# A change to a kernel

A Trainium2 kernel in raw Bass for eight cores. Each change is traced through the code before it is run; then its result is given, and at the end why.

## The inputs

From the reference program:

~~~python
kernel_name = 'mk_seq_postln_d1_jaxref_1024_5a8452'
~~~

The reference program's inputs, by name, type and shape, before any split over the cores:

~~~text
L0_attn_x: float32 [8, 4096, 1024]
L0_attn_Wq: float32 [1024, 1024]
L0_attn_Wk: float32 [1024, 1024]
L0_attn_Wv: float32 [1024, 2048]
L0_attn_Wg: float32 [1024, 2048]
L0_attn_gk_w1: float32 [1024, 16]
L0_attn_gk_w2: float32 [16, 1024]
L0_attn_gk_b2: float32 [1024]
L0_attn_g_norm_w: float32 [512]
L0_attn_Wo: float32 [2048, 1024]
L0_ffn_W_r: float32 [1024, 1024]
L0_ffn_W_k: float32 [1024, 1024]
L0_ffn_W_v: float32 [1024, 1024]
L0_ffn_mu_r: float32 [1024]
L0_ffn_mu_k: float32 [1024]
~~~

## The kernel

This version passes the check below. Parts that the changes do not touch are left out, as marked.

~~~python
import numpy as np
from contextlib import ExitStack
import concourse.bass as bass
import concourse.mybir as mybir
from concourse.bass_utils import run_bass_kernel_spmd
F32 = mybir.dt.float32
BF16 = mybir.dt.bfloat16
AF = mybir.ActivationFunctionType
ALU = mybir.AluOpType
L = 4096
D = 1024
T = 256
NT = L // T
EPS = 1e-5
LN16 = np.float32(np.log(16.0))
S116 = np.float32(1.0 / 16.0)
INV_D = float(1.0 / D)
def build_program():
# ... lines 19 to 23 left out
    wg_d = dt("wg", [4, 128, 4096], F32, kind="ExternalInput")
    wq_d = dt("wq", [2, 128, 4096], F32, kind="ExternalInput")
# ... lines 26 to 38 left out
    out_d = dt("out", [L, D], F32, kind="ExternalOutput")
    o_d = dt("o_scr", [L, 2048], BF16)
    wob_d = dt("wo_scr", [16, 128, 1024], BF16)
    wrb_d = dt("wr_scr", [128, 8192], BF16)
    wkb_d = dt("wk_scr", [128, 8192], BF16)
    wvb_d = dt("wv_scr", [128, 8192], BF16)
    with ExitStack() as ES:
        def sem(name):
            return ES.enter_context(nc.semaphore(name))
        def sems(name, n):
            return [sem(f"{name}{k}") for k in range(n)]
# ... lines 50 to 53 left out
        mhalf = ES.enter_context(nc.sbuf_tensor("mhalf", [128, 2], F32))
        with ExitStack() as P1:
            def sb(name, cols, dt_, rows=128):
                return P1.enter_context(nc.sbuf_tensor(name, [rows, cols], dt_))
            WV = sb("WV", 16384, BF16)
            WQ = sb("WQ", 8192, BF16)
            WK = sb("WK", 8192, BF16)
            WG = sb("WG", 16384, BF16)
# ... lines 62 to 76 stand in the diff
            mask3 = sb("mask3_s", 384, BF16)
            gw1 = sb("gw1_s", 256, BF16)
            gw2 = sb("gw2_s", 1024, BF16)
            z1b = sb("z1b", 256, BF16)
            zb = sb("zb", 1, F32)
# ... lines 82 to 85 left out
        with ExitStack() as P2:
            def sb2(name, cols, dt_):
                return P2.enter_context(nc.sbuf_tensor(name, [128, cols], dt_))
            WO = sb2("WO", 16384, BF16)
            WR2 = sb2("WR2", 8192, BF16)
            WK2 = sb2("WK2", 8192, BF16)
            WV2 = sb2("WV2", 8192, BF16)
# ... lines 93 to 97 left out
            ln2 = sb2("ln2", 16, F32)
# ... lines 99 to 103 left out
            KA = sb2("KA", 2048, BF16)
            RK = sb2("RK", 1024, F32)
            SI = sb2("SI", 2048, F32)
# ... lines 107 to 113 stand in the diff
        s_init = sem("s_init")
        s_wsl, s_wsm, s_wss, s_wcv = sem("s_wsl"), sem("s_wsm"), sem("s_wss"), sem("s_wcv")
        s_z1, s_z, s_vp, s_gp, s_qp, s_kp = sem("s_z1"), sem("s_z"), sem("s_vp"), sem("s_gp"), sem("s_qp"), sem("s_kp")
        s_a, s_o, s_kt, s_st = sem("s_a"), sem("s_o"), sem("s_kt"), sem("s_st")
        s_z1b, s_ez, s_ln, s_cum, s_em, s_eac, s_ep = (
            sem("s_z1b"), sem("s_ez"), sem("s_ln"), sem("s_cum"), sem("s_em"), sem("s_eac"), sem("s_ep"))
        s_va, s_vd, s_sg, s_qe, s_ke, s_kd = sem("s_va"), sem("s_vd"), sem("s_sg"), sem("s_qe"), sem("s_ke"), sem("s_kd")
        s_pm, s_sq, s_rl, s_rr, s_og, s_ktc, s_su, s_sb = (
            sem("s_pm"), sem("s_sq"), sem("s_rl"), sem("s_rr"), sem("s_og"), sem("s_ktc"), sem("s_su"), sem("s_sb"))
        s_kst = sems("s_kst", 2)
        s_os = [sems("s_osa", 4), sems("s_osb", 4)]
        s_w2, s_ot, s_xb = sems("s_w2", 4), sems("s_ot", 2), sems("s_xb", 2)
        s_wo, s_wr, s_wkp, s_wvp, s_yt = sem("s_wo"), sem("s_wr"), sem("s_wkp"), sem("s_wvp"), sems("s_yt", 2)
        s_u, s_sq1, s_l1, s_p1, s_y, s_yb, s_cy = (
            sem("s_u"), sem("s_sq1"), sem("s_l1"), sem("s_p1"), sem("s_y"), sem("s_yb"), sem("s_cy"))
        s_d, s_xr, s_xk, s_si, s_rk, s_ka = sem("s_d"), sem("s_xr"), sem("s_xk"), sem("s_si"), sem("s_rk"), sem("s_ka")
        s_m, s_ad, s_sq2, s_l2, s_p2, s_ou = sem("s_m"), sem("s_ad"), sem("s_sq2"), sem("s_l2"), sem("s_p2"), sem("s_ou")
        s_out = sems("s_out", 2)
        block = ES.enter_context(nc.Block())
        def wait(E, s, v):
            if v > 0:
                E.wait_ge(s, v)
# ... lines 136 to 144 stand in the diff
                names = ["A0", "A1", "o0", "o1", "o2", "o3"]
            for nm in names:
                YSLOT[(j, nm)] = len(YSLOT) % 2
        def py(j, nm):
            return PY[YSLOT[(j, nm)]]
        def tensor_program(E):
            def tok_major(ps, w, xt, tb, half):
                for ng in range(2):
                    blk = half * 2 + ng
                    for kc in range(8):
                        mm = E.matmul(ps[:, ng * 512:(ng + 1) * 512],
# ... lines 156 to 159 left out
            def block_major(ps, w, xt, blk):
                for tb in range(2):
                    for kc in range(8):
                        mm = E.matmul(ps[:, tb * 512:(tb + 1) * 512],
# ... lines 164 to 167 left out
            def key_major(ps, w, sw, xt, half, first):
                if first:
                    E.wait_ge(sw[half], 16)
                for m4 in range(4):
                    for kc in range(8):
                        mm = E.matmul(ps[:, m4 * 256:(m4 + 1) * 256],
# ... lines 174 to 176 left out
            def scores(j, s, hp):
                ps = py(j, f"A{hp}")
                E.wait_ge(s_qe, 2 * s + hp + 1)
                E.wait_ge(s_ke, 2 * s + hp + 1)
                for h2 in range(2):
                    for kc2 in range(2):
                        c = (hp * 4 + h2 * 2 + kc2) * 256
                        E.matmul(ps[:, h2 * 512:h2 * 512 + 256], KT[:, c:c + 128], QT[:, c:c + 256],
                                 start=(kc2 == 0), stop=(kc2 == 1))
                    for kc2 in range(2):
                        c = (hp * 4 + h2 * 2 + kc2) * 256
                        mm = E.matmul(ps[:, h2 * 512 + 256:h2 * 512 + 384], KT[:, c + 128:c + 256],
                                      QT[:, c + 128:c + 256], start=False, stop=(kc2 == 1),
                                      skip_group_check=True)
                mm.then_inc(s_a, 1)
            def chunk_out(j, s, h):
# ... lines 193 to 197 left out
                for tb in range(2):
# ... lines 199 to 203 left out
                    for sk in range(tb + 1):
                        bi = tb + sk
                        mm = E.matmul(ps[:, tb * 512:(tb + 1) * 512],
# ... lines 207 to 210 left out
            def key_transposes(hp):
                ps = py(1, f"kt{hp}")
                E.wait_ge(s_kd, hp + 1)
                for c4 in range(4):
                    for sk in range(2):
                        c = (hp * 4 + c4) * 256 + sk * 128
                        mm = E.matmul(ps[:, c4 * 256 + sk * 128:c4 * 256 + sk * 128 + 128], KD[:, c:c + 128],
                                      ident[:, :], start=True, stop=True)
                mm.then_inc(s_kt, 1)
            def state(j, s, h):
                ps = py(j, f"st{h}")
# ... lines 222 to 226 left out
                for kc2 in range(2):
                    for sk in range(2):
                        mm = E.matmul(ps[:, kc2 * 512:(kc2 + 1) * 512],
# ... lines 230 to 233 left out
            def low_rank(j):
                xt = XT[j % 2]
                E.wait_ge(s_xt[j % 2], 16 * (j // 2 + 1))
                for kc in range(8):
                    g = 32 * (kc % 4)
                    mm = E.matmul(py(j, "gk")[g:g + 32, 0:256], gw1[:, kc * 32:(kc + 1) * 32],
                                  xt[:, kc * 256:(kc + 1) * 256], start=(kc < 4), stop=(kc >= 4))
                mm.then_inc(s_z1, 1)
            def gate_logits(ps, half):
                for m4 in range(4):
                    m = half * 4 + m4
                    mm = E.matmul(ps[:, m4 * 256:(m4 + 1) * 256], gw2[:, m * 128:(m + 1) * 128],
                                  z1b[:, :], start=True, stop=True)
                mm.then_inc(s_z, 1)
            def v_unit(j, n):
                return tok_major(PX[n % 2], WV, XT[j % 2], n % 2, n // 2).then_inc(s_vp, 1)
            def g_unit(j, n):
                return tok_major(PX[n % 2], WG, XT[j % 2], n % 2, n // 2).then_inc(s_gp, 1)
# ... lines 252 to 258 stand in the diff
                    E.wait_ge((s_vd, s_va)[t], b)
                block_major(PX[t], WV, XT[t], b).then_inc(s_vp, 1)
            def g_block(t, b):
                block_major(PX[t], WG, XT[t], b).then_inc(s_gp, 1)
# ... lines 263 to 272 left out
            E.wait_ge(s_z1b, 1)
            gate_logits(py(0, "Z0"), 0)
            gate_logits(py(0, "Z1"), 1)
            v_block(1, 1)
            E.wait_ge(s_wv[2], 16)
            v_block(0, 2)
            v_block(1, 2)
# ... lines 280 to 346 stand in the diff
                    E.wait_ge(s_og, 6)
                else:
                    E.wait_ge(s_su, 8 * (s - 1) + 6)
                low_rank(j)
                if j == 2:
                    E.wait_ge(s_og, 8)
                else:
# ... lines 354 to 366 stand in the diff
                scores(j, s, 1)
                chunk_out(j, s, 0)
                E.wait_ge(s_vd, 2 * j + 1)
                gate_logits(PX[0], 1)
                E.wait_ge(s_ez, 2 * j + 1)
                v_unit(j, 1)
                E.wait_ge(s_pm, 2 * s + 2)
# ... lines 374 to 382 left out
                for n in range(4):
# ... lines 384 to 390 left out
                    if n == 0:
                        E.wait_ge(s_og, 8 * s + 6)
                    elif n == 1:
                        E.wait_ge(s_og, 8 * s + 8)
                    else:
                        E.wait_ge(s_su, 8 * s + 2 * (n - 1))
                    state(j, s, n)
                for half in range(2):
# ... lines 399 to 404 stand in the diff
                    for kc in range(16):
                        mm = E.matmul(ps[:, ng * 512:(ng + 1) * 512],
                                      OT[i % 2][:, kc * 256 + tb * 128:kc * 256 + tb * 128 + 128],
                                      WO[:, kc * 1024 + ng * 512:kc * 1024 + ng * 512 + 512],
                                      start=(kc == 0), stop=(kc == 15))
                mm.then_inc(s_wo, 1)
            s = NT - 1
            E.wait_ge(s_su, 8 * s - 2)
            scores(NT, s, 0)
            E.wait_ge(s_su, 8 * s)
            scores(NT, s, 1)
# ... lines 416 to 441 stand in the diff
                        E.wait_ge(s_si, 2 * (i - 1) + tb + 1)
                    ps = PR[tb]
                    for ng in range(2):
                        for kc in range(8):
                            mm = E.matmul(ps[:, ng * 512:(ng + 1) * 512],
                                          XR[:, kc * 256 + tb * 128:kc * 256 + tb * 128 + 128],
# ... lines 448 to 456 stand in the diff
                    else:
                        E.wait_ge(s_m, 2 * (i - 1) + half + 1)
                    ps = PR[2 + half]
                    for m4 in range(4):
                        m = half * 4 + m4
                        for kc in range(8):
                            mm = E.matmul(ps[:, m4 * 256:(m4 + 1) * 256],
# ... lines 464 to 486 stand in the diff
                E.copy(V[j % 2][:, 2048 + (n // 2) * 1024:2048 + (n // 2) * 1024 + 1024],
                       PX[1][:, :]).then_inc(s_va, 1)
            def v_block_copy(b):
                E.wait_ge(s_vp, 2 * b + 2)
                E.copy(V[1][:, :].rearrange("p (a c) -> p a c", a=2)[:, :, b * 512:(b + 1) * 512],
                       PX[1][:, :].rearrange("p (a c) -> p a c", a=2)).then_inc(s_va, 1)
            def norm(j, s, h):
                ps = py(j, f"o{h}")
                E.wait_ge(s_o, 4 * s + h + 1)
                for tb in range(2):
                    wait(E, s_sq, 8 * s + 2 * h + tb - 1)
                    E.activation(SQJ[:, tb * 512:(tb + 1) * 512], ps[:, tb * 512:(tb + 1) * 512], AF.Square,
                                 accum_out=ssq[:, 2 * h + tb:2 * h + tb + 1]).then_inc(s_sq, 1)
                E.wait_ge(s_sq, 8 * s + 2 * h + 2)
                E.activation(rln[:, 2 * h:2 * h + 2], ssq[:, 2 * h:2 * h + 2], AF.Ln,
                             scale=np.float32(1.0 / 512.0), bias=np.float32(EPS)).then_inc(s_rl, 1)
                E.wait_ge(s_rl, 4 * s + h + 1)
                E.activation(rms[:, 2 * h:2 * h + 2], rln[:, 2 * h:2 * h + 2], AF.Exp,
                             scale=np.float32(-0.5)).then_inc(s_rr, 1)
# ... lines 506 to 530 left out
            def gates(j):
                for n in range(4):
                    E.wait_ge(s_gp, 4 * j + n + 1)
                    if n % 2 == 0:
                        E.wait_ge(s_os[j % 2][n], 16 * (j // 2))
                        E.wait_ge(s_os[j % 2][n + 1], 16 * (j // 2))
                    E.activation(SG[j % 2][:, (n % 2) * 2048 + (n // 2) * 1024:(n % 2) * 2048 + (n // 2) * 1024 + 1024],
                                 PX[n % 2][:, :], AF.Silu).then_inc(s_sg, 1)
            def gate_block(t, b):
# ... lines 540 to 545 stand in the diff
            logits_exp(0, py(0, "Z0"), 0)
            logits_exp(0, py(0, "Z1"), 1)
            logits_ln(0)
            v_block_copy(1)
            v_block_copy(2)
# ... lines 551 to 576 stand in the diff
                logits_exp(j, PX[1], 0)
                norm(j, s, 0)
                logits_exp(j, PX[0], 1)
                logits_ln(j)
                wait(E, s_st, 4 * s)
                v_copy(j, 1, 4 * j + 2)
                norm(j, s, 1)
                norm(j, s, 2)
                decay_q(j)
                v_copy(j, 3, 4 * j + 4)
# ... lines 587 to 594 stand in the diff
                wait(E, s_sq1, 2 * (i - 1) + tb + 1)
                E.activation(SJ[:, tb * 1024:(tb + 1) * 1024], U[i % 3][:, tb * 1024:(tb + 1) * 1024], AF.Square,
                             accum_out=ln1[:, 2 + tb:3 + tb]).then_inc(s_sq1, 1)
            def y_cast(i):
                if i > 0:
                    E.wait_ge(s_yt[(i - 1) % 2], 32 * ((i - 1) // 2 + 1))
                for tb in range(2):
# ... lines 602 to 611 stand in the diff
                wait(E, s_m, 2 * i)
                for tb in range(2):
                    E.wait_ge(s_wr, 2 * i + tb + 1)
                    E.activation(SI[:, tb * 1024:(tb + 1) * 1024], PR[tb][:, :],
                                 AF.Sigmoid).then_inc(s_si, 1)
                wait(E, s_wvp, 2 * i)
# ... lines 618 to 627 left out
                for tb in range(2):
                    E.wait_ge(s_ad, 2 * i + tb + 1)
                    E.wait_ge(s_sq1, 2 * min(i + 2, NT - 1) + tb + 1)
                    wait(E, s_sq2, 2 * (i - 1) + tb + 1)
                    E.activation(SJ[:, tb * 1024:(tb + 1) * 1024], W[i % 2][:, tb * 1024:(tb + 1) * 1024], AF.Square,
                                 accum_out=ln2[:, 2 + tb:3 + tb]).then_inc(s_sq2, 1)
        def vector_program(E):
            E.memset(zb[:, :], 0.0).then_inc(s_init, 1)
# ... lines 636 to 642 stand in the diff
            E.tensor_tensor(gw2[64:65, :], F1[64:65, 0:1024], gw2[64:65, :], ALU.subtract).then_inc(s_init, 2)
            def v_copy(j, n, k):
                E.wait_ge(s_vp, k)
                E.tensor_copy(V[j % 2][:, (n // 2) * 1024:(n // 2) * 1024 + 1024], PX[0][:, :]).then_inc(s_vd, 1)
# ... lines 647 to 650 left out
            def masked(j, s, hp):
                E.wait_ge(s_a, 2 * s + hp + 1)
                E.tensor_tensor(PM[:, hp * 768:(hp + 1) * 768].rearrange("p (a b) -> p a b", a=2),
                                py(j, f"A{hp}")[:, :].rearrange("p (a b) -> p a b", a=2)[:, :, 0:384],
                                mask3[:, :].unsqueeze(1).broadcast_to([128, 2, 384]),
                                ALU.mult).then_inc(s_pm, 1)
            def gated(j, s, h):
                ps = py(j, f"o{h}")
                E.wait_ge(s_rr, 4 * s + h + 1)
                for tb in range(2):
                    g = SG[s % 2][:, tb * 2048 + h * 512:tb * 2048 + (h + 1) * 512]
                    E.scalar_tensor_tensor(g, ps[:, tb * 512:(tb + 1) * 512], rms[:, 2 * h + tb:2 * h + tb + 1], g,
                                           ALU.mult, ALU.mult).then_inc(s_og, 1)
            def sums(j):
                E.wait_ge(s_ln, j + 1)
                for kc in range(8):
                    ins = E.tensor_tensor_scan(F1[:, kc * 256:(kc + 1) * 256], F1[:, kc * 256:(kc + 1) * 256],
                                               F1[:, kc * 256:(kc + 1) * 256], 0.0, ALU.add, ALU.bypass)
                ins.then_inc(s_cum, 1)
            def update(j, s, h):
                E.wait_ge(s_st, 4 * s + h + 1)
                for kc2 in range(2):
                    c = 2 * h + kc2
                    E.scalar_tensor_tensor(S[:, c * 512:(c + 1) * 512], S[:, c * 512:(c + 1) * 512],
                                           EAC[s % 2][:, c:c + 1],
                                           py(j, f"st{h}")[:, kc2 * 512:(kc2 + 1) * 512],
                                           ALU.mult, ALU.add).then_inc(s_su, 1)
                E.wait_ge(s_su, 8 * s + 2 * h + 2)
                wait(E, s_o, 4 * s + h + 1 if s > 0 else 0)
                E.tensor_copy(SB[:, h * 1024:(h + 1) * 1024], S[:, h * 1024:(h + 1) * 1024]).then_inc(s_sb, 1)
            def queries(j, half):
                sl = slice(half * 1024, (half + 1) * 1024)
                E.wait_ge(s_em, j + 1)
                E.wait_ge(s_qp, 2 * j + half + 1)
                E.tensor_tensor(QT[:, sl], PX[half][:, :], F2[:, sl], ALU.mult).then_inc(s_qe, 1)
            def queries_keys(j):
                queries(j, 0)
                queries(j, 1)
                keys(j)
            def keys(j):
                E.wait_ge(s_ep, j + 1)
# ... lines 692 to 698 stand in the diff
                    elif j > 1:
                        E.wait_ge(s_kst[half], 16 * (j - 1))
                    for c in range(half * 4, half * 4 + 4):
                        ins = E.tensor_scalar(KD[:, c * 256:(c + 1) * 256], KT[:, c * 256:(c + 1) * 256],
                                              EAC[j % 2][:, c:c + 1], None, ALU.mult)
                    ins.then_inc(s_kd, 1)
            v_block_copy(0)
            v_block_copy(1)
# ... lines 707 to 726 stand in the diff
                wait(E, s_st, 4 * s)
                v_copy(j, 0, 4 * j + 1)
                masked(j, s, 1)
                gated(j, s, 0)
# ... lines 731 to 733 left out
                gated(j, s, 2)
                gated(j, s, 3)
                for h in range(4):
                    update(j, s, h)
# ... lines 738 to 755 stand in the diff
                    E.wait_ge(s_xb[i % 2], 16 * (i // 2 + 1))
                    wait(E, s_ou, 2 * (i - 2))
                    wait(E, s_yb, 2 * i)
                E.wait_ge(s_wo, 2 * i + tb + 1)
                E.scalar_tensor_tensor(U[i % 3][:, sl], ps[:, :], 1.0, XB[i % 2][:, sl],
                                       ALU.mult, ALU.add, accum_out=ln1[:, tb:tb + 1]).then_inc(s_u, 1)
# ... lines 762 to 769 left out
            def shift(i):
# ... lines 771 to 782 left out
                for kc in range(8):
                    ins = E.scalar_tensor_tensor(XR[:, kc * 256:(kc + 1) * 256], DY[:, kc * 256:(kc + 1) * 256],
                                                 mur[:, kc:kc + 1], yt[:, kc, 15:271], ALU.mult, ALU.add)
                ins.then_inc(s_xr, 1)
                wait(E, s_wkp, 2 * i)
                for kc in range(8):
# ... lines 789 to 800 stand in the diff
                    shift(i + 1)
                if i + 2 < NT:
                    residual1(i + 2, 0, PR[0])
                    residual1(i + 2, 1, PR[1])
                    norm1(i + 2)
                w = W[i % 2]
                wait(E, s_out[i % 2], 16 * (i // 2))
                for tb in range(2):
                    sl = slice(tb * 1024, (tb + 1) * 1024)
                    E.wait_ge(s_wvp, 2 * i + tb + 1)
                    E.tensor_tensor(w[:, sl], PR[2 + tb][:, :], SI[:, sl], ALU.mult).then_inc(s_m, 1)
# ... lines 812 to 822 stand in the diff
            def load_xt(j):
                E.dma_start(out=XT[j % 2][:, :], in_=xt_d[j, :, :]).then_inc(s_xt[j % 2], 16)
# ... lines 825 to 828 left out
            load_xt(1)
            E.dma_start(out=gw1[:, :], in_=gw1_d[:, :]).then_inc(s_gw, 16)
            E.dma_start(out=gw2[:, :], in_=gw2_d[:, :]).then_inc(s_gw, 16)
# ... lines 832 to 853 stand in the diff
                E.tensor_scalar(WSB[:, :], WS[:, :], gnw[:, j % 4:j % 4 + 1], None, ALU.mult).then_inc(s_wsm, 1)
# ... lines 855 to 901 stand in the diff
                    E.wait_ge(s_os[i % 2][h], 16 * (i // 2 + 1))
                E.dma_start_transpose(out=OT[i % 2][:, :].rearrange("p (k t) -> p k t", k=16),
                                      in_=o_d[i * T:(i + 1) * T, :]).then_inc(s_ot[i % 2], 16)
            def load_x(i):
                wait(E, s_u, 2 * (i - 1))
                E.dma_start(out=XB[i % 2][:, :].rearrange("p (a d) -> p a d", a=2),
                            in_=x_d[i * T:(i + 1) * T, :].rearrange("(a p) d -> p a d", p=128)).then_inc(s_xb[i % 2], 16)
            E.wait_ge(s_wss, 16 * NT)
            E.wait_ge(s_vp, 4 * NT)
            E.dma_start(out=WO[:, :].rearrange("p (k c) -> p k c", k=16),
                        in_=wob_d[:, :, :].rearrange("k p c -> p k c")).then_inc(s_w2[0], 16)
            E.wait_ge(s_gp, 4 * NT)
            load_o(0)
            E.wait_ge(s_kp, 2 * NT)
            load_x(0)
            load_o(1)
            E.wait_ge(s_wcv, 48)
# ... lines 919 to 927 stand in the diff
                for tb in range(2):
# ... lines 929 to 941 stand in the diff
        block.gpsimd(gpsimd_program)
        block.sync(sync_program)
# ... lines 944 to 984 left out
~~~

## The check

Each version is built for the chip and then run in the instruction-level simulator with its race detector on. The run must end, and the outputs must be finite and agree with the reference within bounds. A version can fail by a data race, a semaphore race, a deadlock, NaN or inf, wrong values, a read of memory that it has not written, or a refusal by the build. The simulator fills memory that was never written with NaN and refuses most reads of bytes that still belong to an earlier tile. The race detector takes semaphore waits and drains, with what follows from them, as order. Queue order serves between TensorE's matmuls and transposes, except in the row-tile case below; on another engine it does not order a compute instruction's write after an earlier compute instruction's read, whatever the distance. It also counts as data races, when nothing orders them, two engines on one PSUM bank and 32-partition quadrant, reads included; two matmuls from different row tiles of one tiling mode into one bank and quadrant; and two Pool instructions in which different Q7 cores both read or both write the same 16 partitions, the cores being counted from each operand's start partition. A wait on an engine's compute instruction covers its earlier compute instructions. Most reads of SBUF or PSUM bytes last written under another tensor's name are refused, padding included.

## Change 1, to the kernel above

~~~diff
--- before.py
+++ after.py
@@ -62,15 +62,16 @@
             XT = [sb("XT0", 2048, BF16), sb("XT1", 2048, BF16)]
             F1 = sb("F1", 2048, F32)
             F2 = sb("F2", 2048, F32)
+            KD = sb("KD", 2048, BF16)
+            KS = sb("KS", 2048, BF16)
+            S = sb("S", 4096, F32)
+            V, SG = [None, None], [None, None]
+            V[0], SG[0] = sb("V0", 4096, BF16), sb("SG0", 4096, BF16)
             QT = sb("QT", 2048, BF16)
             KT = sb("KT", 2048, BF16)
-            KD = sb("KD", 2048, BF16)
-            KS = sb("KS", 2048, BF16)
             PM = sb("PM", 1536, BF16)
-            V = [sb("V0", 4096, BF16), sb("V1", 4096, BF16)]
-            S = sb("S", 4096, F32)
+            V[1], SG[1] = sb("V1", 4096, BF16), sb("SG1", 4096, BF16)
             SB = sb("SB", 4096, BF16)
-            SG = [sb("SG0", 4096, BF16), sb("SG1", 4096, BF16)]
             WS = sb("WS", 1024, F32)
             WSB = sb("WSB", 1024, BF16)
             SQJ = sb("SQJ", 1024, BF16)
@@ -107,7 +108,7 @@
             W = [sb2("W0", 2048, F32), sb2("W1", 2048, F32)]
         PX = [ES.enter_context(nc.psum_tensor(f"PX{k}", [128, 1024], F32)) for k in range(2)]
         PY = [ES.enter_context(nc.psum_tensor(f"PY{k}", [128, 1024], F32)) for k in range(2)]
-        PR = [PX[0], PX[1], PY[0], PY[1]]
+        PR = [PY[0], PY[1], PX[0], PX[1]]
         s_cst, s_c2, s_gw = sem("s_cst"), sem("s_c2"), sem("s_gw")
         s_wv, s_wg, s_wq, s_wk = sems("s_wv", 4), sems("s_wg", 4), sems("s_wq", 2), sems("s_wk", 2)
         s_xt = sems("s_xt", 2)
@@ -136,9 +137,9 @@
         YSLOT = {}
         for j in range(NT + 1):
             if j == 0:
-                names = ["gk", "Z0", "Z1", "A0", "A1"]
+                names = ["gk", "Z0", "Z1"]
             elif j == 1:
-                names = ["gk", "Z0", "Z1", "kt0", "kt1", "st0", "st1", "st2", "st3", "o0", "o1", "o2", "o3"]
+                names = ["gk", "Z0", "Z1", "kt0", "kt1", "st0", "st1", "st2", "st3", "A0", "A1", "o0", "o1", "o2", "o3"]
             elif j < NT:
                 names = ["gk", "A0", "A1", "o0", "o1", "o2", "o3", "st0", "st1", "st2", "st3"]
             else:
@@ -252,7 +253,6 @@
             def q_unit(j, half):
                 key_major(PX[half], WQ, s_wq, XT[j % 2], half, j == 0).then_inc(s_qp, 1)
             def k_unit(j, half):
-                E.wait_ge(s_qe, 2 * j + half + 1)
                 key_major(PX[half], WK, s_wk, XT[j % 2], half, j == 0).then_inc(s_kp, 1)
             def v_block(t, b):
                 if b > 0:
@@ -280,67 +280,63 @@
             E.wait_ge(s_wv[3], 16)
             v_block(0, 3)
             v_block(1, 3)
-            E.wait_ge(s_vd, 4)
-            q_unit(0, 0)
-            E.wait_ge(s_va, 4)
-            q_unit(0, 1)
+            for b in range(4):
+                E.wait_ge(s_wg[b], 16)
+                if b == 0:
+                    E.wait_ge(s_vd, 4)
+                else:
+                    E.wait_ge(s_sg, 2 * b - 1)
+                g_block(0, b)
+                if b == 0:
+                    E.wait_ge(s_va, 4)
+                else:
+                    E.wait_ge(s_sg, 2 * b)
+                g_block(1, b)
+            E.wait_ge(s_sg, 7)
             k_unit(0, 0)
+            E.wait_ge(s_sg, 8)
             k_unit(0, 1)
             E.wait_ge(s_ez, 1)
-            scores(0, 0, 0)
+            low_rank(1)
+            E.wait_ge(s_z1b, 2)
             E.wait_ge(s_ez, 2)
-            scores(0, 0, 1)
-            E.wait_ge(s_pm, 1)
-            low_rank(1)
-            E.wait_ge(s_cst, 32)
-            E.wait_ge(s_wg[0], 16)
-            E.wait_ge(s_ke, 1)
-            g_block(0, 0)
-            E.wait_ge(s_z1b, 2)
-            E.wait_ge(s_pm, 2)
             gate_logits(py(1, "Z0"), 0)
             gate_logits(py(1, "Z1"), 1)
-            E.wait_ge(s_ke, 2)
-            g_block(1, 0)
+            E.wait_ge(s_cst, 32)
             E.wait_ge(s_ez, 3)
             key_transposes(0)
             E.wait_ge(s_ez, 4)
             key_transposes(1)
-            E.wait_ge(s_wg[1], 16)
-            E.wait_ge(s_sg, 1)
-            g_block(0, 1)
+            E.wait_ge(s_ke, 1)
+            q_unit(0, 0)
             state(1, 0, 0)
-            E.wait_ge(s_sg, 2)
-            g_block(1, 1)
+            E.wait_ge(s_ktc, 2)
             state(1, 0, 1)
-            E.wait_ge(s_sg, 3)
-            q_unit(1, 0)
+            E.wait_ge(s_ke, 2)
+            q_unit(0, 1)
             E.wait_ge(s_su, 2)
             state(1, 0, 2)
-            E.wait_ge(s_sg, 4)
-            q_unit(1, 1)
             E.wait_ge(s_su, 4)
             state(1, 0, 3)
+            E.wait_ge(s_qe, 1)
             k_unit(1, 0)
+            E.wait_ge(s_su, 6)
+            scores(1, 0, 0)
+            E.wait_ge(s_su, 8)
+            scores(1, 0, 1)
+            E.wait_ge(s_qe, 2)
             k_unit(1, 1)
-            E.wait_ge(s_su, 6)
             chunk_out(1, 0, 0)
-            E.wait_ge(s_wg[2], 16)
+            E.wait_ge(s_pm, 2)
+            chunk_out(1, 0, 1)
             E.wait_ge(s_ke, 3)
-            g_block(0, 2)
-            E.wait_ge(s_su, 8)
-            chunk_out(1, 0, 1)
-            E.wait_ge(s_ke, 4)
-            g_block(1, 2)
-            E.wait_ge(s_wg[3], 16)
-            E.wait_ge(s_sg, 5)
-            g_block(0, 3)
+            q_unit(1, 0)
             E.wait_ge(s_og, 2)
             chunk_out(1, 0, 2)
-            E.wait_ge(s_sg, 6)
-            g_block(1, 3)
             E.wait_ge(s_og, 4)
             chunk_out(1, 0, 3)
+            E.wait_ge(s_ke, 4)
+            q_unit(1, 1)
             for j in range(2, NT):
                 s = j - 1
                 if j == 2:
@@ -354,13 +350,13 @@
                     E.wait_ge(s_su, 8 * s)
                 scores(j, s, 0)
                 if j == 2:
-                    E.wait_ge(s_sg, 7)
+                    E.wait_ge(s_qe, 3)
                 else:
                     E.wait_ge(s_ke, 2 * j - 1)
                 v_unit(j, 0)
                 E.wait_ge(s_z1b, j + 1)
                 if j == 2:
-                    E.wait_ge(s_sg, 8)
+                    E.wait_ge(s_qe, 4)
                 else:
                     E.wait_ge(s_ke, 2 * j)
                 gate_logits(PX[1], 0)
@@ -399,6 +395,7 @@
                     E.wait_ge(s_sg, 4 * j + 3 + half)
                     q_unit(j, half)
                 for half in range(2):
+                    E.wait_ge(s_qe, 2 * j + half + 1)
                     k_unit(j, half)
             def out_proj(i, tb, ps):
                 for ng in range(2):
@@ -416,26 +413,25 @@
             E.wait_ge(s_cst, 32)
             E.wait_ge(s_w2[0], 16)
             E.wait_ge(s_ot[0], 16)
-            out_proj(0, 0, PR[0])
+            out_proj(0, 0, PR[2])
             chunk_out(NT, s, 0)
             E.wait_ge(s_pm, 2 * s + 2)
             chunk_out(NT, s, 1)
-            out_proj(0, 1, PR[1])
+            out_proj(0, 1, PR[3])
             E.wait_ge(s_og, 8 * s + 2)
             chunk_out(NT, s, 2)
+            E.wait_ge(s_ot[1], 16)
+            E.wait_ge(s_u, 1)
+            out_proj(1, 0, PR[2])
             E.wait_ge(s_og, 8 * s + 4)
             chunk_out(NT, s, 3)
-            E.wait_ge(s_ot[1], 16)
-            for tb in range(2):
-                E.wait_ge(s_og, 8 * s + (6 if YSLOT[(NT, "o2")] == tb else 8))
-                out_proj(1, tb, PR[2 + tb])
-            for i in range(NT):
+            E.wait_ge(s_u, 2)
+            out_proj(1, 1, PR[3])
+            def ffn_r(i):
                 E.wait_ge(s_xr, i + 1)
-                if i == 0:
-                    E.wait_ge(s_w2[1], 16)
                 for tb in range(2):
                     if i == 0:
-                        E.wait_ge(s_u, tb + 1)
+                        E.wait_ge(s_og, 8 * NT)
                     elif i + 1 < NT:
                         E.wait_ge(s_u, 2 * (i + 1) + tb + 1)
                     else:
@@ -448,9 +444,8 @@
                                           WR2[:, kc * 1024 + ng * 512:kc * 1024 + ng * 512 + 512],
                                           start=(kc == 0), stop=(kc == 7))
                     mm.then_inc(s_wr, 1)
+            def ffn_k(i):
                 E.wait_ge(s_xk, i + 1)
-                if i == 0:
-                    E.wait_ge(s_w2[2], 16)
                 for half in range(2):
                     if i == 0:
                         E.wait_ge(s_u, 3 + half)
@@ -464,23 +459,42 @@
                                           WK2[:, kc * 1024 + m * 128:kc * 1024 + m * 128 + 128],
                                           XK[:, kc * 256:(kc + 1) * 256], start=(kc == 0), stop=(kc == 7))
                     mm.then_inc(s_wkp, 1)
+            def ffn_v(i, tb, kcs):
+                for ng in range(2):
+                    for kc in kcs:
+                        mm = E.matmul(PR[2 + tb][:, ng * 512:(ng + 1) * 512],
+                                      KA[:, kc * 256 + tb * 128:kc * 256 + tb * 128 + 128],
+                                      WV2[:, kc * 1024 + ng * 512:kc * 1024 + ng * 512 + 512],
+                                      start=(kc == 0), stop=(kc == 7))
+                return mm
+            E.wait_ge(s_w2[1], 16)
+            ffn_r(0)
+            E.wait_ge(s_w2[2], 16)
+            ffn_k(0)
+            E.wait_ge(s_w2[3], 16)
+            for i in range(NT - 1):
+                if i > 0:
+                    ffn_r(i)
+                    ffn_k(i)
                 if i + 2 < NT:
                     E.wait_ge(s_ot[i % 2], 16 * (i // 2 + 2))
                     for tb in range(2):
                         E.wait_ge(s_si, 2 * i + tb + 1)
                         out_proj(i + 2, tb, PR[tb])
-                if i == 0:
-                    E.wait_ge(s_w2[3], 16)
+                else:
+                    ffn_r(NT - 1)
                 E.wait_ge(s_ka, 2 * i + 2)
                 for tb in range(2):
-                    ps = PR[2 + tb]
-                    for ng in range(2):
-                        for kc in range(8):
-                            mm = E.matmul(ps[:, ng * 512:(ng + 1) * 512],
-                                          KA[:, kc * 256 + tb * 128:kc * 256 + tb * 128 + 128],
-                                          WV2[:, kc * 1024 + ng * 512:kc * 1024 + ng * 512 + 512],
-                                          start=(kc == 0), stop=(kc == 7))
-                    mm.then_inc(s_wvp, 1)
+                    ffn_v(i, tb, range(8)).then_inc(s_wvp, 1)
+            i = NT - 1
+            ffn_k(i)
+            E.wait_ge(s_ka, 2 * i + 1)
+            ffn_v(i, 0, range(4))
+            E.wait_ge(s_rk, 2 * i + 2)
+            ffn_v(i, 1, range(4))
+            E.wait_ge(s_ka, 2 * i + 2)
+            for tb in range(2):
+                ffn_v(i, tb, range(4, 8)).then_inc(s_wvp, 1)
         def scalar_program(E):
             def v_copy(j, n, k):
                 E.wait_ge(s_vp, k)
@@ -540,6 +554,11 @@
                 E.wait_ge(s_gp, 2 * b + t + 1)
                 E.activation(SG[t][:, :].rearrange("p (a c) -> p a c", a=2)[:, :, b * 512:(b + 1) * 512],
                              PX[t][:, :].rearrange("p (a c) -> p a c", a=2), AF.Silu).then_inc(s_sg, 1)
+            def first_state(h):
+                E.wait_ge(s_st, h + 1)
+                ps = py(1, f"st{h}")
+                E.copy(SB[:, h * 1024:(h + 1) * 1024], ps[:, :]).then_inc(s_sb, 1)
+                E.copy(S[:, h * 1024:(h + 1) * 1024], ps[:, :]).then_inc(s_su, 2)
             E.wait_ge(s_init, 3)
             v_block_copy(0)
             low_rank_copy(0)
@@ -551,26 +570,21 @@
             decay_q(0)
             decay_k(0)
             v_block_copy(3)
+            for b in range(4):
+                gate_block(0, b)
+                gate_block(1, b)
             low_rank_copy(1)
-            gate_block(0, 0)
             logits_exp(1, py(1, "Z0"), 0)
             logits_exp(1, py(1, "Z1"), 1)
             k_copy(0)
             k_copy(1)
             logits_ln(1)
-            gate_block(1, 0)
-            gate_block(0, 1)
-            gate_block(1, 1)
+            for h in range(4):
+                first_state(h)
             decay_q(1)
             decay_k(1)
-            norm(1, 0, 0)
-            gate_block(0, 2)
-            norm(1, 0, 1)
-            gate_block(1, 2)
-            gate_block(0, 3)
-            norm(1, 0, 2)
-            gate_block(1, 3)
-            norm(1, 0, 3)
+            for h in range(4):
+                norm(1, 0, h)
             for j in range(2, NT):
                 s = j - 1
                 low_rank_copy(j)
@@ -587,8 +601,6 @@
                 norm(j, s, 3)
                 decay_k(j)
                 gates(j)
-            for h in range(4):
-                norm(NT, NT - 1, h)
             def square1(i, tb):
                 E.wait_ge(s_u, 2 * i + tb + 1)
                 wait(E, s_sq2, 2 * (i - 3) + tb + 1)
@@ -602,10 +614,15 @@
                     E.wait_ge(s_y, 2 * i + tb + 1)
                     E.copy(YB[:, tb * 1024:(tb + 1) * 1024],
                            U[i % 3][:, tb * 1024:(tb + 1) * 1024]).then_inc(s_yb, 1)
+            s = NT - 1
             square1(0, 0)
+            norm(NT, s, 0)
+            norm(NT, s, 1)
             square1(0, 1)
+            norm(NT, s, 2)
             y_cast(0)
             square1(1, 0)
+            norm(NT, s, 3)
             square1(1, 1)
             y_cast(1)
             for i in range(NT):
@@ -636,7 +653,6 @@
             E.wait_ge(s_init, 1)
             E.memset(zb[32:33, :], 1.0)
             E.memset(zb[64:65, :], 1.0)
-            E.memset(S[:, :], 0.0)
             E.memset(mhalf[:, :], -0.5)
             E.wait_ge(s_gw, 32)
             E.wait_ge(s_c2, 64)
@@ -692,7 +708,11 @@
                 for half in range(2):
                     sl = slice(half * 1024, (half + 1) * 1024)
                     E.wait_ge(s_kp, 2 * j + half + 1)
+                    if j == 1:
+                        E.wait_ge(s_a, half + 1)
                     E.tensor_tensor(KT[:, sl], PX[half][:, :], F1[:, sl], ALU.mult).then_inc(s_ke, 1)
+                    if j == NT - 1:
+                        continue
                     E.wait_ge(s_ke, 2 * j + half + 1)
                     if j == 1:
                         E.wait_ge(s_kt, half + 1)
@@ -707,20 +727,19 @@
             sums(0)
             v_block_copy(2)
             v_block_copy(3)
-            queries_keys(0)
+            keys(0)
+            queries(0, 0)
+            sums(1)
+            queries(0, 1)
             E.wait_ge(s_cst, 32)
-            masked(0, 0, 0)
-            masked(0, 0, 1)
-            sums(1)
-            update(1, 0, 0)
-            update(1, 0, 1)
+            masked(1, 0, 0)
+            masked(1, 0, 1)
+            keys(1)
             queries(1, 0)
-            update(1, 0, 2)
             queries(1, 1)
-            update(1, 0, 3)
-            keys(1)
             for h in range(4):
                 gated(1, 0, h)
+            E.wait_ge(s_su, 8)
             for j in range(2, NT):
                 s = j - 1
                 masked(j, s, 0)
@@ -738,18 +757,16 @@
                 queries_keys(j)
             masked(NT, NT - 1, 0)
             masked(NT, NT - 1, 1)
-            for h in range(4):
-                gated(NT, NT - 1, h)
-            def moments(st, s_sqx, n_sq, s_lx, b, s_px, n_p):
-                E.tensor_scalar(st[:, 4:6], st[:, 0:2], -INV_D, None, ALU.mult).then_inc(s_lx, 1)
+            def moments(st, s_sqx, n_sq, s_lx, b, s_px, n_p, lo=0, hi=2):
+                E.tensor_scalar(st[:, 4 + lo:4 + hi], st[:, 0 + lo:0 + hi], -INV_D, None, ALU.mult).then_inc(s_lx, 1)
                 E.wait_ge(s_lx, b + 1)
-                E.scalar_tensor_tensor(st[:, 6:8], st[:, 4:6], -1.0, st[:, 4:6], ALU.mult, ALU.mult).then_inc(s_lx, 1)
+                E.scalar_tensor_tensor(st[:, 6 + lo:6 + hi], st[:, 4 + lo:4 + hi], -1.0, st[:, 4 + lo:4 + hi], ALU.mult, ALU.mult).then_inc(s_lx, 1)
                 E.wait_ge(s_lx, b + 2)
                 E.wait_ge(s_sqx, n_sq)
-                E.scalar_tensor_tensor(st[:, 8:10], st[:, 2:4], INV_D, st[:, 6:8], ALU.mult, ALU.add).then_inc(s_lx, 1)
+                E.scalar_tensor_tensor(st[:, 8 + lo:8 + hi], st[:, 2 + lo:2 + hi], INV_D, st[:, 6 + lo:6 + hi], ALU.mult, ALU.add).then_inc(s_lx, 1)
                 E.wait_ge(s_lx, b + 3)
                 wait(E, s_px, n_p)
-                E.tensor_scalar(st[:, 10:12], st[:, 8:10], EPS, None, ALU.add).then_inc(s_lx, 1)
+                E.tensor_scalar(st[:, 10 + lo:10 + hi], st[:, 8 + lo:8 + hi], EPS, None, ALU.add).then_inc(s_lx, 1)
             def residual1(i, tb, ps):
                 sl = slice(tb * 1024, (tb + 1) * 1024)
                 if tb == 0:
@@ -789,12 +806,17 @@
                     ins = E.scalar_tensor_tensor(XK[:, kc * 256:(kc + 1) * 256], DY[:, kc * 256:(kc + 1) * 256],
                                                  muk[:, kc:kc + 1], yt[:, kc, 15:271], ALU.mult, ALU.add)
                 ins.then_inc(s_xk, 1)
-            residual1(0, 0, PR[0])
-            residual1(0, 1, PR[1])
+            s = NT - 1
+            residual1(0, 0, PR[2])
+            gated(NT, s, 0)
+            gated(NT, s, 1)
+            residual1(0, 1, PR[3])
             norm1(0)
+            gated(NT, s, 2)
             residual1(1, 0, PR[2])
+            gated(NT, s, 3)
+            shift(0)
             residual1(1, 1, PR[3])
-            shift(0)
             norm1(1)
             for i in range(NT):
                 if i + 1 < NT:
@@ -812,11 +834,15 @@
                     E.wait_ge(s_m, 2 * i + tb + 1)
                     E.scalar_tensor_tensor(w[:, sl], w[:, sl], 1.0, U[i % 3][:, sl], ALU.mult, ALU.add,
                                            accum_out=ln2[:, tb:tb + 1]).then_inc(s_ad, 1)
-                E.wait_ge(s_ad, 2 * i + 2)
-                moments(ln2, s_sq2, 2 * i + 2, s_l2, 4 * i, s_p2, i)
-                E.wait_ge(s_p2, i + 1)
+                if i + 1 < NT:
+                    E.wait_ge(s_ad, 2 * i + 2)
+                    moments(ln2, s_sq2, 2 * i + 2, s_l2, 4 * i, s_p2, i)
+                    E.wait_ge(s_p2, i + 1)
                 for tb in range(2):
                     sl = slice(tb * 1024, (tb + 1) * 1024)
+                    if i + 1 == NT:
+                        moments(ln2, s_sq2, 2 * i + tb + 1, s_l2, 4 * (i + tb), s_p2, i + tb, tb, tb + 1)
+                        E.wait_ge(s_p2, i + tb + 1)
                     E.tensor_scalar(w[:, sl], w[:, sl], ln2[:, 4 + tb:5 + tb], ln2[:, 12 + tb:13 + tb],
                                     ALU.add, ALU.mult).then_inc(s_ou, 1)
         def gpsimd_program(E):
@@ -832,22 +858,21 @@
             load_v(1)
             load_v(2)
             load_v(3)
-            for b in range(2):
-                E.dma_start(out=WQ[:, b * 4096:(b + 1) * 4096], in_=wq_d[b, :, :]).then_inc(s_wq[b], 16)
+            for b in range(4):
+                E.dma_start(out=WG[:, b * 4096:(b + 1) * 4096], in_=wg_d[b, :, :]).then_inc(s_wg[b], 16)
             for b in range(2):
                 E.dma_start(out=WK[:, b * 4096:(b + 1) * 4096], in_=wk_d[b, :, :]).then_inc(s_wk[b], 16)
             E.dma_start(out=mask3[:, :], in_=mask_d[:, :]).then_inc(s_cst, 16)
             E.dma_start(out=ident[:, :], in_=ident_d[:, :]).then_inc(s_cst, 16)
-            for b in range(4):
-                E.dma_start(out=WG[:, b * 4096:(b + 1) * 4096], in_=wg_d[b, :, :]).then_inc(s_wg[b], 16)
+            for b in range(2):
+                E.dma_start(out=WQ[:, b * 4096:(b + 1) * 4096], in_=wq_d[b, :, :]).then_inc(s_wq[b], 16)
+            E.wait_ge(s_qp, 2)
+            load_xt(2)
             E.wait_ge(s_c2, 64)
             for j in range(NT):
-                if 0 < j < NT - 1:
-                    if j == 1:
-                        E.wait_ge(s_gp, 7)
-                    else:
-                        E.wait_ge(s_kp, 2 * j)
-                        E.wait_ge(s_gp, 4 * j)
+                if 1 < j < NT - 1:
+                    E.wait_ge(s_kp, 2 * j)
+                    E.wait_ge(s_qp, 2 * j)
                     load_xt(j + 1)
                 E.wait_ge(s_wsl, 16 * (j + 1))
                 wait(E, s_wss, 16 * j)
@@ -855,47 +880,57 @@
                 if j in (3, 6, 9):
                     src, dst = ((wr2_d, wrb_d), (wk2_d, wkb_d), (wv2_d, wvb_d))[j // 3 - 1]
                     E.dma_start(out=dst[:, :], in_=src[:, :]).then_inc(s_wcv, 16)
-            def power(st, s_lx, n, s_px, s_free, n_free):
+            E.wait_ge(s_kp, 2 * NT)
+            E.wait_ge(s_wcv, 48)
+            E.dma_start(out=WK2[:, :], in_=wkb_d[:, :]).then_inc(s_w2[2], 16)
+            E.dma_start(out=WV2[:, :], in_=wvb_d[:, :]).then_inc(s_w2[3], 16)
+            def power(st, s_lx, n, s_px, s_free, n_free, lo=0, hi=2):
                 E.wait_ge(s_lx, n)
                 wait(E, s_free, n_free)
-                E.tensor_tensor(st[:, 12:14], st[:, 10:12], mhalf[:, :], ALU.pow).then_inc(s_px, 1)
+                E.tensor_tensor(st[:, 12 + lo:12 + hi], st[:, 10 + lo:10 + hi], mhalf[:, lo:hi], ALU.pow).then_inc(s_px, 1)
             power(ln1, s_l1, 4, s_p1, s_y, 0)
             power(ln1, s_l1, 8, s_p1, s_y, 2)
             for i in range(NT):
                 if i + 2 < NT:
                     power(ln1, s_l1, 4 * (i + 3), s_p1, s_y, 2 * (i + 2))
-                power(ln2, s_l2, 4 * (i + 1), s_p2, s_ou, 2 * i)
-                E.wait_ge(s_ou, 2 * i + 2)
-                E.dma_start(out=out_d[i * T:(i + 1) * T, :].rearrange("(a p) d -> p a d", p=128),
-                            in_=W[i % 2][:, :].rearrange("p (a d) -> p a d", a=2)).then_inc(s_out[i % 2], 16)
+                if i + 1 < NT:
+                    power(ln2, s_l2, 4 * (i + 1), s_p2, s_ou, 2 * i)
+                    E.wait_ge(s_ou, 2 * i + 2)
+                    E.dma_start(out=out_d[i * T:(i + 1) * T, :].rearrange("(a p) d -> p a d", p=128),
+                                in_=W[i % 2][:, :].rearrange("p (a d) -> p a d", a=2)).then_inc(s_out[i % 2], 16)
+                else:
+                    power(ln2, s_l2, 4 * i + 4, s_p2, s_ou, 2 * i, 0, 1)
+                    power(ln2, s_l2, 4 * i + 8, s_p2, s_ou, 2 * i, 1, 2)
             E.wait_ge(s_out[0], 16 * (NT // 2))
-            E.wait_ge(s_out[1], 16 * (NT // 2))
+            E.wait_ge(s_out[1], 16 * (NT // 2) + 16)
         def sync_program(E):
             E.dma_start(out=F1[64:65, 0:1024], in_=b2_d[:, :]).then_inc(s_c2, 16)
             E.dma_start(out=gnw[:, :], in_=gnw_d[:, :]).then_inc(s_c2, 16)
             E.dma_start(out=mur[:, :], in_=mur_d[:, :]).then_inc(s_c2, 16)
             E.dma_start(out=muk[:, :], in_=muk_d[:, :]).then_inc(s_c2, 16)
-            def store_o(s):
-                for h in range(4):
-                    E.wait_ge(s_og, 8 * s + 2 * h + 2)
-                    E.dma_start(out=o_d[s * T:(s + 1) * T, h * 512:(h + 1) * 512].rearrange("(a p) c -> p a c", p=128),
-                                in_=SG[s % 2][:, :].rearrange("p (a c) -> p a c", a=2)[:, :, h * 512:(h + 1) * 512]
-                                ).then_inc(s_os[s % 2][h], 16)
+            def store_o(s, h):
+                E.wait_ge(s_og, 8 * s + 2 * h + 2)
+                E.dma_start(out=o_d[s * T:(s + 1) * T, h * 512:(h + 1) * 512].rearrange("(a p) c -> p a c", p=128),
+                            in_=SG[s % 2][:, :].rearrange("p (a c) -> p a c", a=2)[:, :, h * 512:(h + 1) * 512]
+                            ).then_inc(s_os[s % 2][h], 16)
+            E.wait_ge(s_wq[1], 16)
             for j in range(NT):
                 wait(E, s_wsm, j)
                 E.dma_start(out=WS[:, :], in_=wo_d[j, :, :]).then_inc(s_wsl, 16)
                 if j > 1:
-                    store_o(j - 1)
+                    for h in range(4):
+                        store_o(j - 1, h)
                 E.wait_ge(s_wsm, j + 1)
                 E.dma_start(out=wob_d[j, :, :], in_=WSB[:, :]).then_inc(s_wss, 16)
+                if j == 1:
+                    for h in range(4):
+                        store_o(0, h)
                 if 0 < j < NT - 1:
                     E.wait_ge(s_st, 4 * j)
                     for hp in range(2):
                         E.wait_ge(s_kd, 2 * j + hp + 1)
                         E.dma_start_transpose(out=KS[:, hp * 1024:(hp + 1) * 1024].rearrange("p (k t) -> p k t", k=8),
                                               in_=KD[:, hp * 1024:(hp + 1) * 1024]).then_inc(s_kst[hp], 16)
-                if j == 1:
-                    store_o(0)
             def load_o(i):
                 wait(E, s_wo, 2 * (i - 1))
                 for h in range(4):
@@ -919,9 +954,6 @@
             E.dma_start(out=WR2[:, :], in_=wrb_d[:, :]).then_inc(s_w2[1], 16)
             E.wait_ge(s_ke, 2 * NT)
             load_x(1)
-            E.dma_start(out=WK2[:, :], in_=wkb_d[:, :]).then_inc(s_w2[2], 16)
-            store_o(NT - 1)
-            E.dma_start(out=WV2[:, :], in_=wvb_d[:, :]).then_inc(s_w2[3], 16)
             def transpose_y(i):
                 wait(E, s_xk, i - 1)
                 wait(E, s_cy, i)
@@ -929,13 +961,23 @@
                     E.wait_ge(s_yb, 2 * i + tb + 1)
                     E.dma_start_transpose(out=YT[i % 2][:, :].rearrange("p (k t) -> p k t", k=8)[:, :, 16 + tb * 128:144 + tb * 128],
                                           in_=YB[:, tb * 1024:(tb + 1) * 1024]).then_inc(s_yt[i % 2], 16)
+            for h in range(3):
+                store_o(NT - 1, h)
+            transpose_y(0)
+            store_o(NT - 1, 3)
             for i in range(NT):
+                if i > 0:
+                    transpose_y(i)
                 if i + 2 < NT:
                     load_o(i + 2)
                     load_x(i + 2)
-                transpose_y(i)
+            i = NT - 1
+            for tb in range(2):
+                E.wait_ge(s_ou, 2 * i + tb + 1)
+                E.dma_start(out=out_d[i * T + tb * 128:i * T + (tb + 1) * 128, :],
+                            in_=W[i % 2][:, tb * 1024:(tb + 1) * 1024]).then_inc(s_out[i % 2], 16)
             E.wait_ge(s_out[0], 16 * (NT // 2))
-            E.wait_ge(s_out[1], 16 * (NT // 2))
+            E.wait_ge(s_out[1], 16 * (NT // 2) + 16)
         block.tensor(tensor_program)
         block.vector(vector_program)
         block.scalar(scalar_program)
~~~

### Trace

1. The diff, hunk by hunk.
- SBUF list: KD, KS, S, V, SG, QT, KT, PM reordered; same names, sizes and dtypes.
- `PR = [PY[0], PY[1], PX[0], PX[1]]`: the FFN's PSUM names swap.
- `YSLOT`: "A0", "A1" move from j=0 to j=1.
- `k_unit`: its `s_qe` wait moves out to the callers.
- Tensor prologue: gate blocks on PX first, then k(0), low rank 1, transposes, q(0), states, scores, k(1), chunk outputs, q(1).
- Tensor loop: j=2 waits become `s_qe` 3 and 4; `s_qe` wait before `k_unit`.
- Tensor tail: out_proj targets, FFN split into `ffn_r`, `ffn_k`, `ffn_v`.
- Scalar: `first_state` writes SB and S, raising `s_sb` and `s_su`; prologue and tail reordered.
- Vector: S memset gone; `keys` gains an `s_a` wait and skips the last KD; prologue reordered; `moments` by halves; tail reordered.
- Gpsimd and sync: weight loads, XT loads, FFN weight loads, output stores and y transposes reordered.

2. Sizes: the reordered SBUF tensors keep every column count, so the total does not change. The moved order decides what phase 2 overlaps, which is judged in step 9.

3. `YSLOT` by hand: j=0 gives gk 0, Z0 1, Z1 0. j=1 starts at length 3: gk 1, Z0 0, Z1 1, kt0 0, kt1 1, st0 0, st1 1, st2 0, st3 1, A0 0, A1 1, o0 0, o1 1, o2 0, o3 1. The length after j=1 is 18, as before (5+13), so later slots are unchanged.

4. Gate blocks: does `g_block(0, b)` overwrite PX[0] before its reader ends? `E.wait_ge(s_sg, 2 * b - 1)` is the count of `gate_block(0, b-1)`, which comes first in each scalar pair; `2 * b` is `gate_block(1, b-1)`. For b=1 these are 1 and 2; for b=3, 5 and 6. Then k_unit(0,0) waits 7 and k_unit(0,1) waits 8. For b=0, `s_vd` 4 and `s_va` 4 are the four V copies. PX is safe here.

5. PY slots in the prologue: low_rank(1) uses slot 1 after `s_ez` 1 (Z0 of j=0). Z0(1) in slot 0 follows `s_ez` 2, and Z1(1) in slot 1 follows `s_z1b` 2, the reader of gk. kt0 and kt1 follow `s_ez` 3 and 4. st1 in slot 1 follows `s_ktc` 2. st2 follows `s_su` 2 and st3 `s_su` 4; A0 follows 6 and A1 follows 8. Each `first_state(h)` raises `s_su` by 2 after both its PSUM reads, so these counts match.

6. S without its memset: who writes S before the first read? `E.copy(S[:, h * 1024:(h + 1) * 1024], ps[:, :]).then_inc(s_su, 2)` writes all 4096 columns, and the first vector update is behind `E.wait_ge(s_su, 8)`. The old formula with S at zero gives the state product alone, so the value agrees. The two engines' increments of `s_su` and `s_sb` are also split by that wait.

7. Vector and TensorE must now be run against each other. `s_qp` counts: q(0,0) gives 1, q(0,1) 2, q(1,0) 3, q(1,1) 4. Vector's prologue is keys(0), queries(0,0), sums(1), queries(0,1), masked(1,0,0), masked(1,0,1), keys(1), `queries(1, 0)`, `queries(1, 1)`, then `for h in range(4): gated(1, 0, h)`.
Early trips: k_unit(0,0) and (0,1) give `s_kp` 1 and 2; keys(0) gives `s_ke` 1 and 2; q_unit(0,0) and (0,1) give `s_qp` 1 and 2; queries(0,*) give `s_qe` 1 and 2. k_unit(1,0) and (1,1) then give `s_kp` 3 and 4. The scores give `s_a` 1 and 2, and masked gives `s_pm` 1 and 2. keys(1) gives `s_ke` 3 and 4. On the printed lines no cycle stands up to this point, some scalar helpers being left out.

8. Next on TensorE: chunk_out(1,0,0), `s_pm` 2, chunk_out(1,0,1), `E.wait_ge(s_ke, 3)`, `q_unit(1, 0)` giving `s_qp` 3, then `E.wait_ge(s_og, 2)`.
Who raises `s_og`? Only `gated`, in `E.scalar_tensor_tensor(g, ps[:, tb * 512:(tb + 1) * 512], ...).then_inc(s_og, 1)`. Its first call is gated(1,0,0), behind `queries(1, 1)` in Vector's stream.
What does queries(1,1) need? `E.wait_ge(s_qp, 2 * j + half + 1)` is 2+1+1 = 4. The fourth increment is `q_unit(1, 1)`, which TensorE issues only after `E.wait_ge(s_og, 2)`, chunk_out(1,0,2), `E.wait_ge(s_og, 4)`, chunk_out(1,0,3) and `E.wait_ge(s_ke, 4)`.
So Vector holds at `s_qp` 3 of 4 while TensorE holds at `s_og` 0 of 2. The Trainium skill's architecture page says that each engine has its own instruction stream and that they synchronize only through semaphores, so neither can step past its wait. Could another increment help? `s_qp` is raised by `q_unit` alone, and the next call is in the j loop, later on TensorE. Scalar's norm raises `s_rr`, which gated needs, but it cannot run gated. The old order had q_unit(1,1) well ahead of any `s_og` wait, and that is what the change lost. The cycle is closed on every schedule.

9. Remaining places, briefly. F2: queries(0,1) now follows sums(1), so decay_q(1), which writes F2, may no longer be covered by `s_cum`. The body of `decay_q` is left out, so this stays a possible race and nothing is claimed. The phase 2 layout relies on omitted lines too, such as the tensor list between WO and W; those accesses lie after the stall.
The last keys(15) skips KD: `s_kd` then ends at 30, and the sync waits reach 2*14+2 = 30. That closes.
The tail: `moments` by halves uses `4 * (i + tb)`, giving bases 60 and 64 for i=15, and `power` waits 64 and 68. The counts agree. Final `s_out[1]`: 7 full stores plus 2 halves give 9*16 = 144 = `16 * (NT // 2) + 16`. That closes too.

10. Weighing: the cycle between `E.wait_ge(s_og, 2)` on TensorE and `queries(1, 1)` on Vector depends on no timing and no hidden line that could raise either count. A possible F2 race is uncertain and ranks below it. The forecast is that the run stops in the prologue, with TensorE waiting for `s_og` and Vector for `s_qp`.

Verdict before the run: it deadlocks (chance of passing: 3 in 100).

### Result

The version deadlocked.

~~~text
DeadlockException: Deadlock detected!
simulate(): machine quiescent with 5 timeline(s) still parked — deadlock:
  Core 0: PE waits for DVE, DVE waits for PE.
  Core 0: PE is stuck at I-676 (EventSemaphore, just before kernel.py:207): s_og (Sem149) is 0 and must be >= 2. DVE I-9327 (TensorScalarPtr, kernel.py:678) would add 1, but comes 3 instructions after I-9324, where DVE is stuck; 127 more instructions would add to it.
  Core 0: DVE is stuck at I-9324 (EventSemaphore, just before kernel.py:701): s_qp (Sem126) is 3 and must be >= 4. PE I-718 (Matmult, kernel.py:174) would add 1, but comes 42 instructions after I-676, where PE is stuck; 28 more instructions would add to it.
  Core 0: PL is stuck at I-13221 (EventSemaphore, just before kernel.py:850): s_qp (Sem126) is 3 and must be >= 4. PE I-718 (Matmult, kernel.py:174) would add 1, but comes 42 instructions after I-676, where PE is stuck; 28 more instructions would add to it.
  Core 0: ACT is stuck at I-11551 (EventSemaphore, just before kernel.py:512): s_o (Sem129) is 2 and must be >= 3. PE I-680 (Matmult, kernel.py:207) would add 1, but comes 4 instructions after I-676, where PE is stuck; 61 more instructions would add to it.
  Core 0: SP is stuck at I-13451 (EventSemaphore, just before kernel.py:913): s_og (Sem149) is 0 and must be >= 2. DVE I-9327 (TensorScalarPtr, kernel.py:678) would add 1, but comes 3 instructions after I-9324, where DVE is stuck; 127 more instructions would add to it.
~~~

## Trying a fix

Step 8 of the trace found this cycle: PE waits before kernel.py:207 for `s_og` 2 (0), DVE before kernel.py:701 for `s_qp` 4 (3). The repair must issue `q_unit(1, 1)` before any `s_og` wait, keeping `E.wait_ge(s_ke, 4)` to guard PX[1]. PL, ACT and SP only follow.

~~~diff
--- before.py
+++ after.py
@@ -332,10 +332,10 @@
             E.wait_ge(s_ke, 3)
             q_unit(1, 0)
+            E.wait_ge(s_ke, 4)
+            q_unit(1, 1)
             E.wait_ge(s_og, 2)
             chunk_out(1, 0, 2)
             E.wait_ge(s_og, 4)
             chunk_out(1, 0, 3)
-            E.wait_ge(s_ke, 4)
-            q_unit(1, 1)
             for j in range(2, NT):
                 s = j - 1
~~~

`keys(1)` precedes both `queries(1, *)` on Vector, so `s_ke` reaches 4 without `s_og`. Then `s_qp` reaches 4 and `gated` can run. Semaphore totals and space stay unchanged. The main risk is a fault the stall hid: `sums(1)` now precedes `queries(0, 1)`, and the left-out `decay_q` may rely on `s_cum` for F2; the rearranged tail is also untested. A pass is somewhat more likely than not. Chance of passing: 64 in 100.

The patched version stopped with an error in the simulator.

~~~text
RuntimeError: Attempt to update semaphore #197 s_out1 but it's being used by a software dma
~~~

### A second try, on top of the first

The deadlock does not show any more; the first cause is borne out, and a fault that it hid appears. The message names `s_out1`, semaphore 197, held by a software DMA when another agent updates it. Pool stores W[1] for i = 1, 3, ..., 13 and raises `s_out[1]` seven times by 16, to 112. DMAs issued from GpSimd are software ones, as the Trainium skill's DMA page says. Change 1 moved the last store to Sync in two halves, hardware DMAs that also end in `.then_inc(s_out[i % 2], 16)` with i = 15. So one semaphore serves both kinds. The repair must give Sync's halves their own semaphore: the waits become 112 on `s_out[1]` and 32 on the new one. That keeps the split store on Sync, which moving it back to Pool would undo. No other printed semaphore mixes the two.

~~~diff
--- before.py
+++ after.py
@@ -131,4 +131,5 @@
         s_m, s_ad, s_sq2, s_l2, s_p2, s_ou = sem("s_m"), sem("s_ad"), sem("s_sq2"), sem("s_l2"), sem("s_p2"), sem("s_ou")
         s_out = sems("s_out", 2)
+        s_fin = sem("s_fin")
         block = ES.enter_context(nc.Block())
         def wait(E, s, v):
@@ -903,5 +904,5 @@
                     power(ln2, s_l2, 4 * i + 8, s_p2, s_ou, 2 * i, 1, 2)
             E.wait_ge(s_out[0], 16 * (NT // 2))
-            E.wait_ge(s_out[1], 16 * (NT // 2) + 16)
+            E.wait_ge(s_out[1], 16 * (NT // 2) - 16)
         def sync_program(E):
             E.dma_start(out=F1[64:65, 0:1024], in_=b2_d[:, :]).then_inc(s_c2, 16)
@@ -976,7 +977,8 @@
                 E.wait_ge(s_ou, 2 * i + tb + 1)
                 E.dma_start(out=out_d[i * T + tb * 128:i * T + (tb + 1) * 128, :],
-                            in_=W[i % 2][:, tb * 1024:(tb + 1) * 1024]).then_inc(s_out[i % 2], 16)
+                            in_=W[i % 2][:, tb * 1024:(tb + 1) * 1024]).then_inc(s_fin, 16)
             E.wait_ge(s_out[0], 16 * (NT // 2))
-            E.wait_ge(s_out[1], 16 * (NT // 2) + 16)
+            E.wait_ge(s_out[1], 16 * (NT // 2) - 16)
+            E.wait_ge(s_fin, 32)
         block.tensor(tensor_program)
         block.vector(vector_program)
~~~

Each output semaphore now has one kind of DMA. `s_out[1]` ends at 7 * 16 = 112, which Vector's last W[1] wait and both final waits can meet; `s_fin` ends at 32 and only Sync waits for it. One semaphore is added, within the 256 on the core, of which some are reserved. A race in the left-out helpers or wrong values at the end remain possible, but a pass is likely. Chance of passing: 85 in 100.

The patched version passed the check.

The pass confirms that no wait cycle, race or semaphore complaint is left in the check; the patched version was not run on a chip. The patch cures both faults and gives up only the place of `q_unit(1, 1)` after the chunk outputs. The first try's "must issue `q_unit(1, 1)` before any `s_og` wait" is false: putting `gated(1, 0, 0)` and the later `gated` calls ahead of `queries(1, 1)` would also break the cycle. The second try's "must give Sync's halves their own semaphore" is too strict as well: the halves could raise `s_xb[1]`, which on the printed lines only Sync's DMAs raise, with a final wait for 128 + 32 = 160.

## Why change 1 failed

The rule for the first fault comes from the code and the message: each count had one producer, stuck behind the other's wait. The earlier kernel also ran `queries(1, 1)` before every `gated` on VectorE, but its `q_unit(1, 1)` came before any `s_og` wait, and that protected these lines. The Trainium skill's hang guide lists unsatisfiable semaphore waits as a cause of hangs, so a chip would hang too (not run).

The rule for the second fault comes from the simulator's message: a semaphore in use by software DMAs may not be updated by another kind. The earlier kernel stored every W tile from Pool, so `s_out[1]` had one kind of producer. The second run bears this out, as Sync's halves with their own `s_fin` pass. What a chip would do with the shared semaphore was not run.

The trace in hindsight. The forecast of a deadlock was right, by the right cause. Step 8 decided it.

Recounted: 3+15 = 18 slots, `s_kd` 30, power waits 64 and 68, and 9*16 = 144 for `s_out[1]`.

Step 9 checked that last total and not who raises it: seven of the nine increments come from Pool's DMAs and two from Sync's. The first try's run stopped there, so a count that agrees did not settle the semaphore.

Step 9 left F2 open because `decay_q` is left out. The patched version keeps `queries(0, 1)` after `sums(1)` and passes, so the check found no race there. The phase 2 layout doubt of steps 2 and 9 is likewise settled for the simulator only.

To carry over. When one engine's instructions are moved past a semaphore wait, list for each moved producer the count that its consumer needs, and check that the consumer engine's own order does not place the wait's producer after it. When a DMA moves to another engine, check also that its semaphore is not shared between software and hardware DMAs.
